# A change to a kernel

A Trainium2 kernel in raw Bass for eight cores. Each change is traced through the code before it is run; then its result is given, and at the end why.

## The inputs

From the reference program:

~~~python
kernel_name = 'mk_conv_seq_d4_conv_nchw512_r2_236206'
~~~

The reference program's inputs, by name, type and shape, before any split over the cores:

~~~text
x: float32 [8, 256, 32, 32]
L0_conv_gn_w: float32 [256]
L0_conv_gn_b: float32 [256]
L0_conv_wq: float32 [256, 256]
L0_conv_bq: float32 [256]
L0_conv_wk: float32 [256, 256]
L0_conv_bk: float32 [256]
L0_conv_wv: float32 [256, 256]
L0_conv_bv: float32 [256]
L0_conv_wp: float32 [256, 256]
L0_conv_bp: float32 [256]
L1_conv_gn_gamma: float32 [256]
L1_conv_gn_beta: float32 [256]
L1_conv_wq: float32 [256, 256]
L1_conv_bq: float32 [256]
L1_conv_wk: float32 [256, 256]
L1_conv_bk: float32 [256]
L1_conv_wv: float32 [256, 256]
L1_conv_bv: float32 [256]
L1_conv_wp: float32 [256, 256]
L1_conv_bp: float32 [256]
L2_conv_Wq: float32 [32, 256]
L2_conv_bq: float32 [32]
L2_conv_Wk: float32 [32, 256]
L2_conv_bk: float32 [32]
L2_conv_Wv: float32 [256, 256]
L2_conv_bv: float32 [256]
L2_conv_gamma: float32 [1]
L3_conv_w_proj: float32 [256, 768]
L3_conv_b_proj: float32 [768]
L3_conv_w_out: float32 [256, 256]
L3_conv_b_out: float32 [256]
~~~

## The kernel

This version passes the check below. Parts that the changes do not touch are left out, as marked.

~~~python
from contextlib import ExitStack
import concourse.bass as bass
from concourse import mybir
F32 = mybir.dt.float32
F32R = mybir.dt.float32r
ALU = mybir.AluOpType
ACT = mybir.ActivationFunctionType
AX_X = mybir.AxisListType.X
CORES = 8
P = 128
C = 256
CT = C // P
N = 1024
NT = N // P
CH = 512
NCH = N // CH
TCH = CH // P
GROUPS = 32
GN_EPS = 1e-6
D = 32
H = 8
HG = P // D
NG = H // HG
ST = 3 * D
SCALE_C = float(C) ** -0.5
SCALE_D = float(D) ** -0.5
DMA = 16
VW = C + 2
# ... lines 29 to 33 left out
SINGLES = NCH * PAIRS
# ... lines 35 to 37 left out
PV_BANK, DEN_BANK, MAX_BANK = 3, 4, 5
MAX_BANKS = 3
SUM_AT = 4
DIVIDE_AT = 3
DIVIDE_PARTS = 4
ROWS_AT = 4
PROJ_AT = 7
# ... lines 45 to 51 stand in the diff
        SMALL[_l, _name] = (len(SMALL) * CT, CT)
_at = len(SMALL) * CT
for _key, _width in (((2, "bv"), CT), ((2, "gamma"), 1), ((2, "bq"), 1), ((2, "bk"), 1), ((3, "b"), 3 * NG), ((3, "b_out"), CT)):
    SMALL[_key] = (_at, _width)
    _at += _width
NS = _at
def build(nc, x, consts, small_dram, w_gn, w2, w3, out):
    ctx = ExitStack()
    with ctx:
        def sb(name, shape, dt=F32):
            return ctx.enter_context(nc.sbuf_tensor(name, shape, dt))
        def sem(name):
            return ctx.enter_context(nc.semaphore(name))
        def sems(name, n):
            return [sem(f"{name}{i}") for i in range(n)]
        banks = ctx.enter_context(nc.psum_tensor("banks", [P, 8, CH], F32))
        xa = sb("xa", [P, CT, N])
        h = sb("h", [P, CT, N])
        h_hi, h_lo = sb("h_hi", [P, CT, N], F32R), sb("h_lo", [P, CT, N], F32R)
        u_hi, u_lo = sb("u_hi", [P, CT, N], F32R), sb("u_lo", [P, CT, N], F32R)
        v_hi, v_lo = sb("v_hi", [P, NT, C], F32R), sb("v_lo", [P, NT, C], F32R)
        PB = 3
        probs = sb("probs", [P, PB, N])
        turned = sb("turned", [P, NCH, 2, NT, CH], F32R)
        q2, k2 = u_hi[0:ST, 0, :], u_hi[0:ST, 1, :]
# ... lines 77 to 91 left out
        ident, gmean = ident_mean[:, 0, :], ident_mean[:, 1, :]
        ones = sb("ones", [P, D])
        bq_wide = sb("bq_wide", [P, 2, CT, P])
        u_b = sb("u_b", [P, 2, CT])
        o_b = sb("o_b", [P, 3, CT])
# ... lines 97 to 103 left out
        gm, dm, vv, ve = (sb(n, [P, CT]) for n in ("gm", "dm", "vv", "ve"))
        neg_half = sb("neg_half", [P, CT])
        neg_one = sb("neg_one", [P, 1])
        neg_scale = sb("neg_scale", [P, 1])
        rstd, gn_s, gn_t = (sb(n, [P, CT]) for n in ("rstd", "gn_s", "gn_t"))
        t_row, row_max, full_max, bias, den, rden = (sb(n, [P, NT]) for n in ("t_row", "row_max", "full_max", "bias", "den", "rden"))
# ... lines 110 to 115 left out
        probs3 = [h.rearrange("p t n -> p (t n)"), probs[:, 0:2, :].rearrange("p b n -> p (b n)"), raw23[:, 0:HG * CH],
                  sb("probs3a", [P, HG * CH]), sb("probs3b", [P, HG * CH])]
        probs3 = [b.rearrange("p (h n) -> p h n", h=HG) for b in probs3]
        heads_raw = probs[:, 2, 0:CH]
        rden3 = sb("rden3", [P, CH])
        rden_turned = sb("rden_turned", [P, CH // D])
# ... lines 122 to 126 left out
        ones_set, set_for_pool, bq_wide_set = sem("ones_set"), sem("set_for_pool"), sem("bq_wide_set")
        uw_made, vw_made, bias_made = sems("uw_made", 2), sems("vw_made", 2), sems("bias_made", 2)
        uw_hi_done, uw_lo_done, vw_hi_done, vw_lo_done = (sems(n, 2) for n in ("uw_hi_done", "uw_lo_done", "vw_hi_done", "vw_lo_done"))
        bias_done = sems("bias_done", 2)
        gamma_done, ob2_done = sem("gamma_done"), sem("ob2_done")
        w2_hi, w2_lo, w3_hi, w3_lo = sem("w2_hi"), sem("w2_lo"), sem("w3_hi"), sem("w3_lo")
        chain = sem("chain")
        stats_made = sem("stats_made")
        mv_made, gmean_made, gvar_in, gvar_made, ve_made, rstd_made, norm_made = (
            sems(n, 2) for n in ("mv_made", "gmean_made", "gvar_in", "gvar_made", "ve_made", "rstd_made", "norm_made"))
        h_made = sems("h_made", 2)
# ... lines 138 to 145 stand in the diff
        first_made, first_done = sem("first_made"), sem("first_done")
        max3_made, max3_done, head_max_made, rows_made, rows_done = (sem(n) for n in ("max3_made", "max3_done", "head_max_made", "rows_made", "rows_done"))
        rows_placed = sems("rows_placed", BLK)
        ring3_full, ring3_free, pv3_made, pv3_copied = sem("ring3_full"), sem("ring3_free"), sem("pv3_made"), sem("pv3_copied")
        sum3_done, sum3_used, den3_made = sem("sum3_done"), sem("sum3_used"), sem("den3_made")
        inverted, heads_div, proj_made, out_done, stored = (sem(n) for n in ("inverted", "heads_div", "proj_made", "out_done", "stored"))
        def tile(t):
            return slice(t * P, (t + 1) * P)
        def chunk(ch):
            return slice(ch * CH, (ch + 1) * CH)
        def pair(first):
            return banks[:, first:first + 2, :].rearrange("p a n -> p (a n)")
        def value_banks(j2):
            return 4 + 2 * (j2 % 2)
        def turned_half(part, it, half):
            return turned[:, it // TCH, part, half * TCH:(half + 1) * TCH, tile(it % TCH)]
        def turn_bank(half):
# ... lines 163 to 177 stand in the diff
            return sum(kind != "v" for kind, _, _ in UNITS[:n])
        def unit_whole(k):
            return probs3[PB3 - 1][:, k % HG, :]
        def stack_of(kind, g, ch):
            n = [k == kind and of == g and ch in chunks for k, of, chunks in STACKS].index(True)
            return stacked[n], 3 * DMA * (HG - POOL_HEADS if n == POOL_STACK else HG)
# ... lines 184 to 256 left out
        def _(pe):
            mm = nc.tensor.matmul
            def mm3(dst, lhs, rhs, first, last):
                for n, (i, j) in enumerate(((0, 0), (0, 1), (1, 0))):
                    ins = mm(dst, lhs[i], rhs[j], start=first and n == 0, stop=last and n == 2)
                return ins
            def halves(both, *at):
                return [b[at] for b in both]
# ... lines 265 to 274 left out
            def make_v_weights(l, t):
                if t == 0:
                    pe.wait_ge(wvp_loaded[l], DMA)
                for m in range(CT):
                    mm(banks[:, VW_BANK + t, 0:C], raw[:, l, 2, m, tile(t)], raw[:, l, 3, m, :], start=m == 0, stop=m == CT - 1)
                for m in range(CT):
                    ins = mm(banks[:, VW_BANK + t, C:VW], raw[:, l, 0, m, tile(t)], col(l, "bk")[:, m:m + 1].to_broadcast([P, VW - C]), start=m == 0, stop=m == CT - 1)
                ins.then_inc(vw_made[l], 1)
# ... lines 283 to 307 left out
            def convolve_u(l, k):
# ... lines 309 to 317 left out
                if l < 2:
# ... lines 319 to 322 left out
                    for t in range(CT):
                        pe.wait_ge(lo_done[l], CT * ch + t + 1)
                        ins = mm(banks[:, k, :], u_w[0][:, t, tile(which)], h_lo[:, t, chunk(ch)], start=False, stop=t == CT - 1)
                else:
                    for t in range(CT):
                        pe.wait_ge(lo_done[l], CT * ch + t + 1)
                        ins = mm3(banks[0:ST, k, :], halves(qk_w2, full, which, t), halves(h_both, full, t, chunk(ch)), t == 0, t == CT - 1)
                ins.then_inc(u_made[l], 1)
            def convolve_values(l, j2):
                if j2 == 0 and l == 2:
                    pe.wait_ge(w2_lo, 2)
                if j2 == 0 and l < 2:
                    pe.wait_ge(vw_lo_done[l], 1)
                if j2 == 1 and l:
                    pe.wait_ge(x_new[l - 1], CT * NCH)
                if j2 >= 2:
                    pe.wait_ge(v_lo_done[l], j2 - 1)
                w, width = (v_w, VW) if l < 2 else (v_w2, C)
                for e in range(2):
                    for t in range(CT):
                        ins = mm3(banks[:, value_banks(j2) + e, 0:width], halves(h_both, full, t, tile(2 * j2 + e)), halves(w, full, t),
                                  t == 0, t == CT - 1)
                ins.then_inc(v_made[l], 1)
            def scores(l, it):
                if it < 2:
                    pe.wait_ge(u_lo_done[l], 4)
                else:
# ... lines 350 to 360 stand in the diff
                for half in range(NCH):
                    if it == 0:
                        pe.wait_ge(v_lo_done[l], 3)
                    else:
                        pe.wait_ge(turned_lo[l], halves_turned(it - 1, half))
                    for j in range(TCH):
                        ins = nc.tensor.transpose(turn_bank(half)[:, j, :], probs[:, it % PB, tile(half * TCH + j)], ident)
                    ins.then_inc(turn_made[l], 1)
            def weigh(l, ch, mt, keys):
                if keys[0] == 0:
                    if mt == 0:
                        pe.wait_ge(turned_lo[l], halves_turned(TCH * (ch + 1) - 1, NCH - 1))
                    if ch == 0:
                        pe.wait_ge(v_lo_done[l], NT // 2)
                    else:
                        pe.wait_ge(x_new[l], mt + 1)
                for jt in keys:
                    ins = mm3(banks[:, 6 + mt, :], halves(v_both, full, jt, tile(mt)), [turned[:, ch, part, jt, :] for part in range(2)],
                              jt == 0, jt == NT - 1)
                if keys[-1] == NT - 1:
# ... lines 381 to 400 stand in the diff
                convolve_values(l, 3)
                for it in range(2, NT):
# ... lines 403 to 425 stand in the diff
            group_variance(0)
            make_u_weights(0)
            make_biases(0)
            attend(0)
            make_v_weights(1, 0)
            group_mean(1)
# ... lines 432 to 438 stand in the diff
                pe.wait_ge(lo_done[3], CT * ((at if kind != "v" else at // 2) + 1))
                if n == 0:
                    pe.wait_ge(w3_lo, 3)
                if BESIDE <= n < 2 * BESIDE:
                    pe.wait_ge(x_new[2], CT + 1 + n - BESIDE)
# ... lines 444 to 448 left out
                if kind == "v":
                    for e in range(2):
                        for t in range(CT):
                            ins = mm3(dst[:, e * C:(e + 1) * C], halves(h_both, full, t, tile(2 * at + e)), halves(w_qkv3, full, 2, t), t == 0, t == CT - 1)
                else:
                    for t in range(CT):
                        ins = mm3(dst, halves(w_qkv3, full, "qk".index(kind), t, tile(g)), halves(h_both, full, t, chunk(at)), t == 0, t == CT - 1)
                ins.then_inc(unit_made, 1)
            def first_maxima(half, t):
                pe.wait_ge(unit_hi, 1 + unit_index("k", 0, half))
                if half or t:
                    pe.wait_ge(first_done, NCH * (half * TCH + t))
                for hd in range(HG):
                    rows = slice(D * hd, D * (hd + 1))
                    ins = mm(banks[:, FIRST_BANK + hd, :], qk3[0][0][0][rows, tile(t)], qk3[0][1][0][rows, chunk(half)], start=True, stop=True)
                    if hd % 2:
                        ins.then_inc(first_made, 1)
            def row_max3(c):
                n, m = 1 + c // SINGLES, c % SINGLES
                hd, t, half = m // (NCH * TCH), m // NCH % TCH, m % NCH
# ... lines 469 to 506 left out
            def weigh3(s):
                n, jt = s // NT, s % NT
# ... lines 509 to 513 left out
                for hd in range(HG):
                    ins = mm(banks[D * hd:D * (hd + 1), PV_BANK, :], v3[:, jt, (n // NCH * HG + hd) * D:(n // NCH * HG + hd + 1) * D],
                             probs3[s % PB3][:, hd, :], start=jt == 0, stop=jt == NT - 1)
                ins.then_inc(pv3_made, 1)
            def add_denominators(s, first, last):
                for hd in range(HG):
                    ins = mm(banks[D * hd:D * (hd + 1), DEN_BANK, :], ones[:, :], probs3[s % PB3][:, hd, :], start=first, stop=last)
                return ins
            def denominators(k):
                n, at = k // (NT // 2), k % (NT // 2)
                pe.wait_ge(sum3_done, k + 1)
                if at == 0 and n:
                    pe.wait_ge(inverted, (DIVIDE_PARTS - 1) * (n - 1) + 1)
                ins = add_denominators(2 * k, at == 0, at == NT // 2 - 1)
                ins.then_inc(sum3_used, 1)
            def project(ch, t, groups):
                pe.wait_ge(heads_div, groups[-1] * NCH + ch + 1)
                if ch:
                    pe.wait_ge(out_done, t + 1)
                elif t == 0:
                    pe.wait_ge(max3_done, (BLK - 1) * SINGLES)
                for group in groups:
# ... lines 536 to 557 stand in the diff
            for c in range(maxima_before(0)):
                row_max3(c)
            for s in range(STEPS3):
                n, jt = s // NT, s % NT
                maxima = list(maxima_by(s))
                for hd in range(HG):
# ... lines 564 to 566 left out
                for c in maxima[HG:]:
# ... lines 568 to 587 left out
        def _(act):
            run = nc.scalar.activation
# ... lines 590 to 594 left out
            def split_v_weights(l):
                act.wait_ge(vw_made[l], CT)
                run(v_w[0][:, :, :], banks[:, VW_BANK:VW_BANK + CT, 0:VW], ACT.Copy).then_inc(vw_hi_done[l], 1)
# ... lines 598 to 601 left out
            def split_input(l, ch, tiles=range(CT)):
                for t in tiles:
                    act.wait_ge(x_new[l - 1], CT * ch + t + 1)
                    run(h_hi[:, t, chunk(ch)], xa[:, t, chunk(ch)], ACT.Copy).then_inc(hi_done[l], 1)
            def split_u(l, k):
                which, ch = k % 2, k // 2
                act.wait_ge(u_made[l], k + 1)
                if l < 2:
                    if k == 0:
                        act.wait_ge(bias_done[l], 1)
                    run(u_hi[:, which, chunk(ch)], banks[:, k, :], ACT.Identity, bias=u_b[:, l, which:which + 1]).then_inc(u_hi_done[l], 1)
                else:
                    run((q2, k2)[which][:, chunk(ch)], banks[0:ST, k, :], ACT.Identity, bias=col(2, ("bq", "bk")[which])[0:ST, :]).then_inc(u_hi_done[l], 1)
            def split_values(l, j2):
                act.wait_ge(v_made[l], j2 + 1)
                first = value_banks(j2)
                run(v_hi[:, 2 * j2:2 * j2 + 2, :], banks[:, first:first + 2, 0:C], ACT.Copy).then_inc(v_hi_done[l], 1)
            def exps(l, it):
# ... lines 620 to 648 stand in the diff
                split_values(l, 3)
                for it in range(2, NT):
                    if it > 2:
                        if it >= LAG[l]:
                            split_turned(l, it - LAG[l])
                        exps(l, it)
                    else:
                        exps(l, it)
                        if it >= LAG[l]:
# ... lines 658 to 663 stand in the diff
            attend(0)
            split_u_weights(1)
            act.wait_ge(w2_loaded, DMA)
            run(qk_w2[0].rearrange("p a t c -> p (a t c)"), raw_qk2, ACT.Copy).then_inc(w2_hi, 1)
            act.wait_ge(gamma_done, 1)
            run(v_w2[0].rearrange("p t c -> p (t c)"), gamma_wv, ACT.Copy).then_inc(w2_hi, 1)
            normalise(1, 0)
            normalise(1, 1)
            attend(1)
            split_input(2, 0)
            act.wait_ge(w3_loaded, DMA)
# ... lines 675 to 682 stand in the diff
                if kind == "v":
                    run(v3[:, 2 * at:2 * at + 2, :].rearrange("p t c -> p (t c)"), unit_bank(n), ACT.Copy).then_inc(unit_hi, 1)
                else:
                    part = "qk".index(kind)
                    run(qk3[g][part][0][:, chunk(at)], unit_bank(n), ACT.Identity, bias=col(3, "b")[:, part * NG + g:part * NG + g + 1]).then_inc(unit_hi, 1)
            def unit_entire(n):
                kind, g, at = UNITS[n]
                if kind == "v":
                    return
                part, k = "qk".index(kind), qk_before(n)
                if k >= HG:
# ... lines 694 to 731 left out
            for s in range(STEPS3):
                n, jt = s // NT, s % NT
# ... lines 734 to 739 left out
        def _(pool):
            tt = nc.gpsimd.tensor_tensor
            pool.wait_ge(set_for_pool, 1)
            pool.wait_ge(small_loaded, DMA)
            for l in range(2):
                tt(bq_wide[:, l, :, :], ones[:, 0:1].unsqueeze(2).to_broadcast([P, CT, P]), col(l, "bq").unsqueeze(2).to_broadcast([P, CT, P]),
                   ALU.mult).then_inc(bq_wide_set, 1)
            def attend(l):
                for it in range(NT):
                    pool.wait_ge(exp_done[l], it + 1)
# ... lines 750 to 763 stand in the diff
                pool.wait_ge(ones_placed, g + 1)
            def unit_low(n):
                kind, g, at = UNITS[n]
                if kind == "v":
# ... lines 768 to 770 left out
                tt(lo[:, chunk(at)], unit_whole(qk_before(n)), hi[:, chunk(at)].bitcast(F32), ALU.subtract).then_inc(unit_lo, 1)
            place_ones(0)
            for n in range(BESIDE):
# ... lines 774 to 797 left out
        def _(dve):
            tt, ts, stt = nc.vector.tensor_tensor, nc.vector.tensor_scalar, nc.vector.scalar_tensor_tensor
            links = [0]
            def link(ins):
                links[0] += 1
                ins.then_inc(chain, 1)
                dve.wait_ge(chain, links[0])
# ... lines 805 to 835 left out
            def split_input(l, ch, tiles=range(CT)):
                for t in tiles:
                    dve.wait_ge(hi_done[l], ch * CT + t + 1)
                    tt(h_lo[:, t, chunk(ch)], xa[:, t, chunk(ch)], h_hi[:, t, chunk(ch)].bitcast(F32), ALU.subtract).then_inc(lo_done[l], 1)
# ... lines 840 to 842 left out
            def split_v_weights(l):
                dve.wait_ge(vw_hi_done[l], 1)
                tt(v_w[1][:, :, :], banks[:, VW_BANK:VW_BANK + CT, 0:VW], v_w[0][:, :, :].bitcast(F32), ALU.subtract).then_inc(vw_lo_done[l], 1)
# ... lines 846 to 852 left out
            def split_u(l, k):
                which, ch = k % 2, k // 2
                dve.wait_ge(u_hi_done[l], k + 1)
                if l < 2:
                    stt(out=u_lo[:, which, chunk(ch)], in0=banks[:, k, :], scalar=u_b[:, l, which:which + 1],
                        in1=u_hi[:, which, chunk(ch)].bitcast(F32), op0=ALU.add, op1=ALU.subtract).then_inc(u_lo_done[l], 1)
                else:
                    rows = (slice(2 * D, 3 * D), slice(D, 2 * D))[which]
                    low = u_hi[rows, which, chunk(ch)]
                    stt(out=low, in0=banks[rows, k, :], scalar=col(2, ("bq", "bk")[which])[rows, :], in1=low.bitcast(F32),
                        op0=ALU.add, op1=ALU.subtract).then_inc(u_lo_done[l], 1)
            def split_values(l, j2):
                first = value_banks(j2)
                dve.wait_ge(v_hi_done[l], j2 + 1)
                if l < 2:
                    ts(t_row[:, 2 * j2:2 * j2 + 2].unsqueeze(2), banks[:, first:first + 2, C:C + 1], t_b[:, l:l + 1], None, ALU.add).then_inc(t_made[l], 1)
                tt(v_lo[:, 2 * j2:2 * j2 + 2, :], banks[:, first:first + 2, 0:C], v_hi[:, 2 * j2:2 * j2 + 2, :].bitcast(F32), ALU.subtract).then_inc(v_lo_done[l], 1)
            def row_maximum(l, it):
# ... lines 871 to 882 stand in the diff
                    tt(turned_half(1, it, half), turn_bank(half), turned_half(0, it, half).bitcast(F32), ALU.subtract).then_inc(turned_lo[l], 1)
            def finish(l, ch, mt):
                dve.wait_ge(acc_made[l], ch * CT + mt + 1)
# ... lines 886 to 924 stand in the diff
            dve.wait_ge(small_loaded, DMA)
            normalise(0)
            split_normalised(0, 0)
            split_u_weights(0)
            keep_biases(0)
            split_normalised(0, 1)
            attend(0)
            dve.wait_ge(x_new[0], CT)
# ... lines 933 to 939 left out
            tt(v_w2[1].rearrange("p t c -> p (t c)"), gamma_wv, v_w2[0].rearrange("p t c -> p (t c)").bitcast(F32), ALU.subtract).then_inc(w2_lo, 1)
            for t in range(CT):
                finish(0, 1, t)
                dve.wait_ge(x_new[0], CT + t + 1)
                statistics(1, [t])
            normalise(1)
            split_normalised(1, 0)
            split_normalised(1, 1)
            attend(1)
            split_input(2, 0)
# ... lines 950 to 961 stand in the diff
                nc.vector.tensor_reduce(half_max[:, n % 2, m // NCH, m % NCH:m % NCH + 1], max_bank(c), AX_X, ALU.max).then_inc(max3_done, 1)
                if m == SINGLES - 1:
                    dve.wait_ge(max3_done, c + 1)
                    join_halves(n)
            def join_halves(n):
                nc.vector.tensor_reduce(head_max[:, n, :], half_max[:, n % 2, :, :], AX_X, ALU.max).then_inc(head_max_made, 1)
            def first_maxima(half, t):
                of_heads = half_max[:, 0, :, half].rearrange("p (h t) -> p h t", h=HG)
                for at in range(0, HG, 2):
                    dve.wait_ge(first_made, NCH * (half * TCH + t) + at // 2 + 1)
                    nc.vector.tensor_reduce(of_heads[:, at:at + 2, t], banks[:, FIRST_BANK + at:FIRST_BANK + at + 2, :], AX_X, ALU.max).then_inc(first_done, 1)
            def invert_denominators(n, part):
# ... lines 974 to 981 left out
                else:
                    dve.wait_ge(inverted, (DIVIDE_PARTS - 1) * n + part)
                    if part == 1:
                        nc.vector.reciprocal(rden_turned[:, :], rden3[:, :].rearrange("p (b d) -> p b d", d=D)[:, :, 0]).then_inc(inverted, 1)
                    else:
                        nc.vector.transpose(rden3[:, :], rden_turned[:, :].unsqueeze(2).to_broadcast([P, CH // D, D])).then_inc(inverted, 1)
            def divide_last():
                n = BLK - 1
                dve.wait_ge(inverted, (DIVIDE_PARTS - 1) * BLK)
                dve.wait_ge(pv3_made, STEPS3)
                tt(heads[:, n // NCH, chunk(n % NCH)], banks[:, PV_BANK, :], rden3[:, :], ALU.mult).then_inc(heads_div, 1)
            def add_projection(ch, t):
# ... lines 994 to 1007 stand in the diff
            join_halves(0)
            for c in range(maxima_before(0)):
                row_max3(c)
            for s in range(STEPS3):
                n, jt = s // NT, s % NT
# ... lines 1013 to 1015 left out
                if n and 0 <= jt - DIVIDE_AT < DIVIDE_PARTS - 1:
                    invert_denominators(n - 1, jt - DIVIDE_AT)
# ... lines 1018 to 1065 left out
~~~

## The check

Each version is built for the chip and then run in the instruction-level simulator with its race detector on. The run must end, and the outputs must be finite and agree with the reference within bounds. A version can fail by a data race, a semaphore race, a deadlock, NaN or inf, wrong values, a read of memory that it has not written, or a refusal by the build. The simulator fills memory that was never written with NaN and refuses most reads of bytes that still belong to an earlier tile. The race detector takes semaphore waits and drains, with what follows from them, as order. Queue order serves between TensorE's matmuls and transposes, except in the row-tile case below; on another engine it does not order a compute instruction's write after an earlier compute instruction's read, whatever the distance. It also counts as data races, when nothing orders them, two engines on one PSUM bank and 32-partition quadrant, reads included; two matmuls from different row tiles of one tiling mode into one bank and quadrant; and two Pool instructions in which different Q7 cores both read or both write the same 16 partitions, the cores being counted from each operand's start partition. A wait on an engine's compute instruction covers its earlier compute instructions. Most reads of SBUF or PSUM bytes last written under another tensor's name are refused, padding included.

## Change 1, to the kernel above

~~~diff
--- before.py
+++ after.py
@@ -45,7 +45,11 @@
 STACKS = [("q", 0, (0,)), ("k", 0, (0,)), ("k", 0, (1,)), ("q", 0, (1,)), ("k", 1, (0, 1)), ("q", 1, (0, 1))]
 POOL_STACK = 3
 POOL_HEADS = 2
-LAG = (2, 2, 3)
+LAG = (2, 2)
+RING2 = (4, 5, 2)
+DEN2_BANK = 3
+PROBS2 = 2 * HG
+LEAD2 = 3
 SMALL = {}
 for _l in range(2):
     for _name in ("gn_w", "gn_b", "bq", "bk", "bv", "bp"):
@@ -138,8 +142,12 @@
         hi_done, lo_done = sems("hi_done", 4), sems("lo_done", 4)
         u_made, u_hi_done, u_lo_done = sems("u_made", 3), sems("u_hi_done", 3), sems("u_lo_done", 3)
         v_made, v_hi_done, v_lo_done, t_made = sems("v_made", 3), sems("v_hi_done", 3), sems("v_lo_done", 3), sems("t_made", 2)
-        s_made, bias_set, exp_done, rden_done, p_done = (sems(n, 3) for n in ("s_made", "bias_set", "exp_done", "rden_done", "p_done"))
-        turn_made, turned_hi, turned_lo = sems("turn_made", 3), sems("turned_hi", 3), sems("turned_lo", 3)
+        s_made, bias_set, exp_done, rden_done, p_done = (sems(n, 2) for n in ("s_made", "bias_set", "exp_done", "rden_done", "p_done"))
+        turn_made, turned_hi, turned_lo = sems("turn_made", 2), sems("turned_hi", 2), sems("turned_lo", 2)
+        max2_made, max2_done, rows2_made, rows2_placed, ones2_placed = (sem(n) for n in ("max2_made", "max2_done", "rows2_made", "rows2_placed", "ones2_placed"))
+        s2_made, p2_hi, p2_lo, fold_set, den2_added = (sem(n) for n in ("s2_made", "p2_hi", "p2_lo", "fold_set", "den2_added"))
+        den2_turned, den2_folded, den2_inverted, rden2_made, weighted2 = (
+            sem(n) for n in ("den2_turned", "den2_folded", "den2_inverted", "rden2_made", "weighted2"))
         acc_made, x_new = sems("acc_made", 3), sems("x_new", 3)
         unit_made, unit_hi, unit_full, unit_lo = sem("unit_made"), sem("unit_hi"), sem("unit_full"), sem("unit_lo")
         stacked, pool_stacked, ones_placed = sems("stacked", len(STACKS)), sem("pool_stacked"), sem("ones_placed")
@@ -163,15 +171,28 @@
             return banks[:, 4 + half, :].rearrange("p (j n) -> p j n", n=P)
         def halves_turned(it, half):
             return NCH * it + half + 1
+        ones2, minus2 = u_hi[ST:ST + 1, 1, :], u_hi[ST:ST + 1, 0, :]
+        q2_max, k2_ones = u_hi[0:ST + 1, 0, :], u_hi[0:ST + 1, 1, :]
+        fold = bq_wide[:, 0, 0, :]
+        def whole2(i):
+            return probs3[(1, 3)[i % PROBS2 // HG]][:, i % HG, :]
+        def ring2(i):
+            return banks[:, RING2[i % len(RING2)], :]
+        def acc2(ch, mt):
+            return banks[:, (6, 0)[ch] + mt, :]
+        def max2_pair(it):
+            return pair(2 * (it % 2) if it < TCH else 0)
+        def weight2(part, i):
+            return turned[:, i // NT, part, i % NT, :]
         VW_BANK = 4
         UNITS = [("q", 0, 0), ("k", 0, 0), ("v", 0, 0), ("v", 0, 1), ("k", 0, 1), ("q", 0, 1),
                  ("q", 1, 0), ("k", 1, 0), ("v", 0, 2), ("v", 0, 3), ("k", 1, 1), ("q", 1, 1)]
-        UNIT_BANKS = (0, 1, 6, 7)
+        UNIT_BANKS = (6, 7, 0, 1)
         BESIDE = 2
         LATE = 1
         FIRST_BANK = 2
-        START3 = [("unit", 2), ("unit", 3), ("unit", 4), ("unit", 5), ("first", 0), ("unit", 6), ("first", 1), ("unit", 7), ("first", 2),
-                  ("unit", 8), ("first", 3), ("unit", 9), ("unit", 10)]
+        START3 = [("unit", 2), ("first", 2), ("unit", 3), ("first", 3), ("unit", 4), ("unit", 5), ("first", 4), ("unit", 6), ("first", 5), ("unit", 7),
+                  ("first", 6), ("unit", 8), ("first", 7), ("unit", 9), ("unit", 10)]
         def unit_bank(n):
             return banks[:, UNIT_BANKS[n % len(UNIT_BANKS)], :]
         def qk_before(n):
@@ -350,11 +371,8 @@
                     pe.wait_ge(exp_done[l], it - 1)
                 for half in range(NCH):
                     dst = banks[:, 2 * (it % 2) + half, :]
-                    if l == 2:
-                        ins = mm(dst, q2[:, tile(it)], k2[:, chunk(half)], start=True, stop=True)
-                    else:
-                        for t in range(CT):
-                            ins = mm3(dst, halves(u_both, full, t, tile(it)), halves(h_both, full, t, chunk(half)), t == 0, t == CT - 1)
+                    for t in range(CT):
+                        ins = mm3(dst, halves(u_both, full, t, tile(it)), halves(h_both, full, t, chunk(half)), t == 0, t == CT - 1)
                 ins.then_inc(s_made[l], 1)
             def turn(l, it):
                 pe.wait_ge(p_done[l], it + 1)
@@ -381,20 +399,12 @@
                     ins.then_inc(acc_made[l], 1)
             def attend(l):
                 all_keys, early, late = range(NT), range(NT // 2), range(NT // 2, NT)
-                if l < 2:
-                    for k in range(4):
-                        convolve_u(l, k)
-                        if l == 0 and k < CT:
-                            make_v_weights(0, k)
-                    convolve_values(l, 0)
-                    convolve_values(l, 1)
-                else:
-                    convolve_u(l, 0)
-                    convolve_u(l, 1)
-                    convolve_values(l, 0)
-                    convolve_values(l, 1)
-                    convolve_u(l, 2)
-                    convolve_u(l, 3)
+                for k in range(4):
+                    convolve_u(l, k)
+                    if l == 0 and k < CT:
+                        make_v_weights(0, k)
+                convolve_values(l, 0)
+                convolve_values(l, 1)
                 scores(l, 0)
                 scores(l, 1)
                 convolve_values(l, 2)
@@ -403,23 +413,63 @@
                     scores(l, it)
                     if it >= LAG[l]:
                         turn(l, it - LAG[l])
-                if l < 2:
-                    weigh(l, 0, 0, all_keys)
-                    turn(l, NT - 2)
-                else:
-                    weigh(l, 0, 0, early)
-                    turn(l, NT - 3)
-                    weigh(l, 0, 0, late)
-                    turn(l, NT - 2)
+                weigh(l, 0, 0, all_keys)
+                turn(l, NT - 2)
                 weigh(l, 0, 1, early)
                 turn(l, NT - 1)
                 weigh(l, 0, 1, late)
                 if l == 0:
                     make_u_weights(1)
                     make_biases(1)
-                if l < 2:
-                    weigh(l, 1, 0, all_keys)
-                    weigh(l, 1, 1, all_keys)
+                weigh(l, 1, 0, all_keys)
+                weigh(l, 1, 1, all_keys)
+            def row_max2(it):
+                if it == 0:
+                    pe.wait_ge(u_lo_done[2], 4)
+                if it == TCH:
+                    pe.wait_ge(rows2_placed, 1)
+                if it >= 2:
+                    pe.wait_ge(max2_done, it - 1 if it < TCH else it)
+                for half in range(NCH):
+                    ins = mm(max2_pair(it)[:, chunk(half)], q2[:, tile(it)], k2[:, chunk(half)], start=True, stop=True)
+                ins.then_inc(max2_made, 1)
+            def turn_max2(ch):
+                pe.wait_ge(max2_done, TCH * (ch + 1))
+                for t in range(TCH):
+                    it = TCH * ch + t
+                    ins = mm(banks[ST:ST + 1, 0, tile(t)], row_max[:, it:it + 1], ident, start=True, stop=True)
+                ins.then_inc(rows2_made, 1)
+            def score2(i):
+                pe.wait_ge(rows2_placed, i // NT + 1)
+                if i == 0:
+                    pe.wait_ge(ones2_placed, 1)
+                    pe.wait_ge(v_lo_done[2], 3)
+                    pe.wait_ge(max2_done, TCH)
+                if i >= len(RING2):
+                    pe.wait_ge(p2_hi, i - len(RING2) + 1)
+                mm(ring2(i), k2_ones[:, tile(i % NT)], q2_max[:, chunk(i // NT)], start=True, stop=True).then_inc(s2_made, 1)
+            def weigh2(ch, mt, keys):
+                if keys[0] == 0:
+                    pe.wait_ge(v_lo_done[2], NT // 2)
+                    if ch:
+                        pe.wait_ge(rows2_placed, NCH)
+                for jt in keys:
+                    i = ch * NT + jt
+                    pe.wait_ge(p2_lo, i + 1)
+                    ins = mm3(acc2(ch, mt), halves(v_both, full, jt, tile(mt)), [weight2(part, i) for part in range(2)], jt == 0, jt == NT - 1)
+                if keys[-1] == NT - 1:
+                    ins.then_inc(acc_made[2], 1)
+            def denominators2(ch, part):
+                if ch:
+                    pe.wait_ge(den2_inverted, ch)
+                pe.wait_ge(p2_hi, ch * NT + (part + 1) * HG)
+                for a in range(HG):
+                    ins = mm(banks[D * a:D * (a + 1), DEN2_BANK, :], ones[:, :], whole2(ch * NT + part * HG + a), start=part == 0, stop=part == 1)
+                ins.then_inc(den2_added, 1)
+            def fold_denominators2(ch):
+                pe.wait_ge(den2_turned, ch + 1)
+                pe.wait_ge(fold_set, 1)
+                mm(banks[:, DEN2_BANK, 0:CH // D], fold, rden3[:, :].rearrange("p (b d) -> p b d", d=D)[:, :, 0], start=True, stop=True).then_inc(den2_folded, 1)
             pe.wait_ge(consts_loaded, DMA)
             pe.wait_ge(small_loaded, DMA)
             group_mean(0)
@@ -432,7 +482,42 @@
             group_variance(1)
             make_v_weights(1, 1)
             attend(1)
-            attend(2)
+            for k in range(4):
+                convolve_u(2, k)
+            convolve_values(2, 0)
+            convolve_values(2, 1)
+            row_max2(0)
+            row_max2(1)
+            convolve_values(2, 2)
+            row_max2(2)
+            row_max2(3)
+            turn_max2(0)
+            convolve_values(2, 3)
+            for i in range(LEAD2):
+                score2(i)
+            for jt in range(NT):
+                if jt < TCH:
+                    row_max2(TCH + jt)
+                elif jt == TCH:
+                    turn_max2(1)
+                weigh2(0, 0, range(jt, jt + 1))
+                weigh2(0, 1, range(jt, jt + 1))
+                score2(jt + LEAD2)
+                if jt == TCH - 1:
+                    denominators2(0, 0)
+            denominators2(0, 1)
+            for jt in range(TCH):
+                weigh2(1, 0, range(jt, jt + 1))
+                weigh2(1, 1, range(jt, jt + 1))
+                score2(NT + jt + LEAD2)
+                if jt == 1:
+                    fold_denominators2(0)
+            for jt in range(TCH, NT):
+                weigh2(1, 0, range(jt, jt + 1))
+                if NT + jt + LEAD2 < 2 * NT:
+                    score2(NT + jt + LEAD2)
+            denominators2(1, 0)
+            denominators2(1, 1)
             def convolve3(n):
                 kind, g, at = UNITS[n]
                 dst = unit_bank(n)
@@ -536,22 +621,19 @@
                     ins = mm(proj_bank(t), out_w[:, group, tile(t)], heads[:, group, chunk(ch)], start=group == 0, stop=group == NG - 1)
                 if groups[-1] == NG - 1:
                     ins.then_inc(proj_made, 1)
-            weigh(2, 1, 0, range(NT // 2))
-            for n in range(BESIDE):
-                convolve3(n)
-            weigh(2, 1, 0, range(NT // 2, NT))
+            convolve3(0)
+            fold_denominators2(1)
+            convolve3(1)
+            weigh2(1, 1, range(TCH, NT - 1))
+            pe.wait_ge(den2_inverted, NCH)
             first_maxima(0, 0)
-            weigh(2, 1, 1, range(3))
+            weigh2(1, 1, range(NT - 1, NT))
             first_maxima(0, 1)
-            weigh(2, 1, 1, range(3, 6))
-            first_maxima(0, 2)
-            weigh(2, 1, 1, range(6, NT))
-            first_maxima(0, 3)
             for what, n in START3:
                 if what == "unit":
                     convolve3(n)
                 else:
-                    first_maxima(1, n)
+                    first_maxima(n // TCH, n % TCH)
             turn_max3(0)
             for n in range(len(UNITS) - LATE, len(UNITS)):
                 convolve3(n)
@@ -620,29 +702,21 @@
                 act.wait_ge(bias_set[l], it + 1)
                 if it >= PB:
                     act.wait_ge(turn_made[l], halves_turned(it - PB, NCH - 1))
-                run(probs[:, it % PB, :], pair(2 * (it % 2)), ACT.Exp, bias=bias[:, it:it + 1], scale=SCALE_C if l < 2 else 1.0,
+                run(probs[:, it % PB, :], pair(2 * (it % 2)), ACT.Exp, bias=bias[:, it:it + 1], scale=SCALE_C,
                     accum_out=den[:, it:it + 1]).then_inc(exp_done[l], 1)
             def split_turned(l, it):
                 for half in range(NCH):
                     act.wait_ge(turn_made[l], halves_turned(it, half))
                     run(turned_half(0, it, half), turn_bank(half), ACT.Copy).then_inc(turned_hi[l], 1)
             def attend(l):
-                if l < 2:
-                    if l:
+                if l:
+                    split_v_weights(l)
+                for k in range(4):
+                    split_u(l, k)
+                    if l == 0 and k == 1:
                         split_v_weights(l)
-                    for k in range(4):
-                        split_u(l, k)
-                        if l == 0 and k == 1:
-                            split_v_weights(l)
-                    split_values(l, 0)
-                    split_values(l, 1)
-                else:
-                    split_u(l, 0)
-                    split_u(l, 1)
-                    split_values(l, 0)
-                    split_values(l, 1)
-                    split_u(l, 2)
-                    split_u(l, 3)
+                split_values(l, 0)
+                split_values(l, 1)
                 exps(l, 0)
                 split_values(l, 2)
                 exps(l, 1)
@@ -658,6 +732,16 @@
                             split_turned(l, it - LAG[l])
                 for it in range(NT - LAG[l], NT):
                     split_turned(l, it)
+            def place_rows2(ch):
+                act.wait_ge(rows2_made, ch + 1)
+                run(minus2[:, chunk(ch)], banks[ST:ST + 1, 0, :], ACT.Copy, scale=-1.0).then_inc(rows2_placed, 1)
+            def exp2(i):
+                act.wait_ge(s2_made, i + 1)
+                if i >= PROBS2:
+                    act.wait_ge(p2_lo, i - PROBS2 + 1)
+                    act.wait_ge(den2_added, (i - PROBS2) // HG + 1)
+                run(whole2(i), ring2(i), ACT.Exp)
+                run(weight2(0, i), ring2(i), ACT.Exp).then_inc(p2_hi, 1)
             normalise(0, 0)
             split_u_weights(0)
             normalise(0, 1)
@@ -675,8 +759,18 @@
             for part in range(3):
                 run(w_qkv3[0][:, part], raw3[:, part], ACT.Copy).then_inc(w3_hi, 1)
             split_input(2, 1)
-            attend(2)
-            split_input(3, 0)
+            for k in range(4):
+                split_u(2, k)
+            for j2 in range(3):
+                split_values(2, j2)
+            place_rows2(0)
+            split_values(2, 3)
+            for i in range(2 * NT):
+                if i == NT:
+                    place_rows2(1)
+                exp2(i)
+                if i == NT + NT - 3:
+                    split_input(3, 0)
             def unit_high(n):
                 kind, g, at = UNITS[n]
                 act.wait_ge(unit_made, n + 1)
@@ -750,14 +844,16 @@
                     tt(rden[:, it:it + 1], den[:, it:it + 1], neg_one[:, :], ALU.pow).then_inc(rden_done[l], 1)
                     pool.wait_ge(rden_done[l], it + 1)
                     tt(probs[:, it % PB, :], probs[:, it % PB, :], rden[:, it:it + 1].to_broadcast([P, N]), ALU.mult).then_inc(p_done[l], 1)
-            for l in range(3):
-                if l < 2:
-                    pool.wait_ge(ve_made[l], 1)
-                    tt(rstd[:, :], ve[:, :], neg_half[:, :], ALU.pow).then_inc(rstd_made[l], 1)
+            for l in range(2):
+                pool.wait_ge(ve_made[l], 1)
+                tt(rstd[:, :], ve[:, :], neg_half[:, :], ALU.pow).then_inc(rstd_made[l], 1)
                 if l == 0:
                     pool.wait_ge(w2_loaded, DMA)
                     tt(gamma_wv, raw_v2, col(2, "gamma").to_broadcast([P, CT * C]), ALU.mult).then_inc(gamma_done, 1)
                 attend(l)
+            pool.wait_ge(p_done[1], NT)
+            nc.gpsimd.memset(ones2.bitcast(F32), 1.0).then_inc(ones2_placed, 1)
+            pool.wait_ge(ones2_placed, 1)
             def place_ones(g):
                 pool.wait_ge(acc_made[2], CT * (g + 1))
                 nc.gpsimd.memset(stacks[g][1][ST:ST + 1, :, :].bitcast(F32), 1.0).then_inc(ones_placed, 1)
@@ -871,12 +967,9 @@
                 at = slice(it, it + 1)
                 dve.wait_ge(s_made[l], it + 1)
                 link(nc.vector.tensor_reduce(row_max[:, at], pair(2 * (it % 2)), AX_X, ALU.max))
-                if l < 2:
-                    dve.wait_ge(t_made[l], it // 2 + 1)
-                    link(tt(full_max[:, at], row_max[:, at], t_row[:, at], ALU.add))
-                    stt(out=bias[:, at], in0=full_max[:, at], scalar=t_row[:, at], in1=neg_scale[:, :], op0=ALU.subtract, op1=ALU.mult).then_inc(bias_set[l], 1)
-                else:
-                    ts(bias[:, at], row_max[:, at], -1.0, None, ALU.mult).then_inc(bias_set[l], 1)
+                dve.wait_ge(t_made[l], it // 2 + 1)
+                link(tt(full_max[:, at], row_max[:, at], t_row[:, at], ALU.add))
+                stt(out=bias[:, at], in0=full_max[:, at], scalar=t_row[:, at], in1=neg_scale[:, :], op0=ALU.subtract, op1=ALU.mult).then_inc(bias_set[l], 1)
             def split_turned(l, it):
                 for half in range(NCH):
                     dve.wait_ge(turned_hi[l], halves_turned(it, half))
@@ -886,39 +979,51 @@
                 stt(out=xa[:, mt, chunk(ch)], in0=banks[:, 6 + mt, :], scalar=o_b[:, l, mt:mt + 1], in1=xa[:, mt, chunk(ch)],
                     op0=ALU.add, op1=ALU.add).then_inc(x_new[l], 1)
             def attend(l):
-                if l < 2:
-                    if l:
+                if l:
+                    split_v_weights(l)
+                for k in range(4):
+                    split_u(l, k)
+                    if l == 0 and k == 1:
                         split_v_weights(l)
-                    for k in range(4):
-                        split_u(l, k)
-                        if l == 0 and k == 1:
-                            split_v_weights(l)
-                    split_values(l, 0)
-                    split_values(l, 1)
-                else:
-                    split_u(l, 0)
-                    split_u(l, 1)
-                    split_values(l, 0)
-                    split_values(l, 1)
-                    split_u(l, 2)
-                    split_u(l, 3)
+                split_values(l, 0)
+                split_values(l, 1)
                 row_maximum(l, 0)
                 row_maximum(l, 1)
                 split_values(l, 2)
-                if l < 2:
-                    split_values(l, 3)
+                split_values(l, 3)
                 for it in range(2, NT):
                     row_maximum(l, it)
-                    if l == 2 and it == 2:
-                        split_values(l, 3)
                     if it >= LAG[l]:
                         split_turned(l, it - LAG[l])
-                if l == 2:
-                    split_turned(l, NT - 3)
                 finish(l, 0, 0)
                 split_turned(l, NT - 2)
                 split_turned(l, NT - 1)
                 finish(l, 0, 1)
+            def set_fold():
+                of_ident = ident.rearrange("p (a r) -> p r a", a=P // D)
+                link(nc.vector.tensor_reduce(fold[:, 0:D], of_ident, AX_X, ALU.add))
+                nc.vector.tensor_copy(fold[:, D:P].rearrange("p (a r) -> p a r", r=D), fold[:, 0:D].unsqueeze(1).to_broadcast([P, P // D - 1, D])).then_inc(fold_set, 1)
+            def row_max2(it):
+                dve.wait_ge(max2_made, it + 1)
+                nc.vector.tensor_reduce(row_max[:, it:it + 1], max2_pair(it), AX_X, ALU.max).then_inc(max2_done, 1)
+            def low2(i):
+                dve.wait_ge(p2_hi, i + 1)
+                tt(weight2(1, i), whole2(i), weight2(0, i).bitcast(F32), ALU.subtract).then_inc(p2_lo, 1)
+            def turn_denominators2(ch):
+                dve.wait_ge(den2_added, NT // HG * (ch + 1))
+                nc.vector.transpose(rden3[:, :], banks[:, DEN2_BANK, :]).then_inc(den2_turned, 1)
+            def invert_denominators2(ch):
+                dve.wait_ge(den2_folded, ch + 1)
+                nc.vector.reciprocal(rden_turned[:, :], banks[:, DEN2_BANK, 0:CH // D]).then_inc(den2_inverted, 1)
+                dve.wait_ge(den2_inverted, ch + 1)
+                nc.vector.transpose(rden3[:, :], rden_turned[:, :].unsqueeze(2).to_broadcast([P, CH // D, D])).then_inc(rden2_made, 1)
+            def finish2(ch, mt):
+                dve.wait_ge(rden2_made, ch + 1)
+                dve.wait_ge(acc_made[2], CT * ch + mt + 1)
+                tt(h[:, mt, chunk(ch)], acc2(ch, mt), rden3[:, :], ALU.mult).then_inc(weighted2, 1)
+                dve.wait_ge(weighted2, CT * ch + mt + 1)
+                stt(out=xa[:, mt, chunk(ch)], in0=h[:, mt, chunk(ch)], scalar=o_b[:, 2, mt:mt + 1], in1=xa[:, mt, chunk(ch)],
+                    op0=ALU.add, op1=ALU.add).then_inc(x_new[2], 1)
             for ch in range(NCH):
                 dve.wait_ge(x_loaded[ch], DMA * CT)
                 statistics(ch)
@@ -950,12 +1055,34 @@
             for part in range(3):
                 dve.wait_ge(w3_hi, part + 1)
                 tt(w_qkv3[1][:, part], raw3[:, part], w_qkv3[0][:, part].bitcast(F32), ALU.subtract).then_inc(w3_lo, 1)
+            set_fold()
             finish(1, 1, 0)
             finish(1, 1, 1)
             split_input(2, 1)
             dve.wait_ge(ob2_done, 1)
-            attend(2)
-            split_input(3, 0)
+            for k in range(4):
+                split_u(2, k)
+            row_max2(0)
+            split_values(2, 0)
+            row_max2(1)
+            split_values(2, 1)
+            row_max2(2)
+            row_max2(3)
+            split_values(2, 2)
+            split_values(2, 3)
+            for i in range(2 * NT):
+                low2(i)
+                if i < TCH:
+                    row_max2(TCH + i)
+                if i == NT:
+                    turn_denominators2(0)
+                if i == NT + 1:
+                    invert_denominators2(0)
+                if i == NT + 2:
+                    finish2(0, 0)
+                    finish2(0, 1)
+                if i == 2 * NT - 3:
+                    split_input(3, 0)
             def row_max3(c):
                 n, m = 1 + c // SINGLES, c % SINGLES
                 dve.wait_ge(max3_made, c + 1)
@@ -994,14 +1121,15 @@
                 dve.wait_ge(proj_made, ch * CT + t + 1)
                 stt(out=xa[:, t, chunk(ch)], in0=proj_bank(t), scalar=out_b[:, t:t + 1], in1=xa[:, t, chunk(ch)],
                     op0=ALU.add, op1=ALU.add).then_inc(out_done, 1)
+            turn_denominators2(1)
+            invert_denominators2(1)
+            finish2(1, 0)
             first_maxima(0, 0)
-            finish(2, 1, 0)
-            first_maxima(0, 1)
-            first_maxima(0, 2)
-            finish(2, 1, 1)
+            finish2(1, 1)
             dve.wait_ge(lo_done[3], CT + 1)
             split_input(3, 1, [1])
-            first_maxima(0, 3)
+            for t in range(1, TCH):
+                first_maxima(0, t)
             for t in range(TCH):
                 first_maxima(1, t)
             dve.wait_ge(first_done, 2 * NCH * TCH)
~~~

### Trace

1. Hunks in order.
 - Constants: `LAG` loses layer 2. `RING2 = (4, 5, 2)`, `DEN2_BANK = 3`, `PROBS2 = 8` and `LEAD2 = 3` are new.
 - Semaphores: eight arrays go from 3 to 2 entries and fifteen single ones are added.
 - Views: row 96 of `u_hi` (`ones2`, `minus2`), `fold` in `bq_wide`, `whole2` in `probs3[1]` and `probs3[3]`, `weight2` in `turned`, `acc2` in banks 6, 7, 0, 1. `UNIT_BANKS` is rotated and `START3` reordered.
 - PE: layer 2 becomes row maxima, transposed scores, weighing and denominators. The start of attention 3 is rearranged.
 - ACT: `place_rows2`, `exp2`, and `split_input(3, 0)` moved inside the loop.
 - Pool: layer 2 scaling goes, a memset of `ones2` comes.
 - DVE: `set_fold`, `row_max2`, `low2`, the denominator chain, `finish2`, reordered first maxima.

2. Semaphores: eight arrays lose one entry each and fifteen are added, net +7. The full count cannot be formed from the printed lines. No new SBUF tensor appears.

3. Is row 96 written before it is read, and free when written? Pool waits `p_done[1] >= 8` before the memset. Each scale follows `exp_done[1]`, which follows `s_made[1]`, so layer 1's reads of `u_hi` are over. That wait also separates the memset (core 0 counted from partition 96) from the preceding 128-partition Pool writes, and `ones2_placed` is waited afterwards by Pool and by `score2(0)`. `minus2` is written by ACT after `rows2_made`, and `score2` waits `rows2_placed >= i // NT + 1`. The splits write only rows 0..95. All 97 rows have a writer under the name `u_hi`.

4. Is the arithmetic right? `score2` gives out[key, query] = k·q + 1·(-max). `turn_max2` gives `row_max`ᵀ·ident, [1, 128] at partition 96, a legal column tile. Rounding of -max to F32R is one common shift per query and cancels between numerator and denominator.

5. Banks 0..3 at the start. `row_max2(0)` waits `u_lo_done[2] >= 4`, which frees the convolved banks. it=2 (banks 0, 1) waits `max2_done >= 1`, and it=3 waits 2. `turn_max2(0)` waits 4 and writes bank 0. `row_max2(4)` waits `rows2_placed >= 1` and `max2_done >= 4`, it=5 waits 5, it=7 waits 7. `turn_max2(1)` waits 8. `weigh2(1, ...)` on banks 0, 1 waits `rows2_placed >= 2`, so both DVE and ACT have left them.

6. Ring banks. `value_banks` uses 4, 5 for j2=0, 2 and 6, 7 for 1, 3. `score2(0)` waits `v_lo_done[2] >= 3` and `max2_done >= 4`, so banks 4, 5, 2 are free. i=3 waits `p2_hi >= 1`, i=15 waits 13. Both exps of `exp2` read the bank and the second increments, so the wait covers both. `low2` reads SBUF only. `weigh2(0, ...)` on 6, 7 waits `v_lo_done[2] >= 4`.

7. Buffers of `exp2`. i=8 rewrites `whole2(0)` after `p2_lo >= 1` and `den2_added >= 1`; i=12 waits `p2_lo >= 5`, `den2_added >= 2`; i=15 waits 8 and 2. Slots 0..3 are read by denominators part 0, 4..7 by part 1, matching. Layer 1's transposes of `probs` and reads of `turned` lie earlier on PE than the scores whose `s2_made` ACT waits.

8. Can the queues lock? PE at jt=3 runs `denominators2(0, 0)` on `p2_hi >= 4`. At jt=4 `turn_max2(1)` needs `max2_done` 8, which DVE reaches after `low2(3)`. Then `score2(7)` feeds `exp2(7)`, and ACT reaches `place_rows2(1)`. `score2(8)` at jt=5 waits `rows2_placed` 2 and gets it. DVE at i=8 does `low2(8)` and then waits `den2_added >= 2`, given after PE's jt=7. PE's `fold_denominators2(0)` comes after `weigh2` of index 9, needing `p2_lo >= 10`; DVE performs `low2(9)` before `invert_denominators2(0)`. At i=13 ACT waits `x_new[2]` 1 and 2, which DVE gave at i=10. No cycle.

9. Denominator chain. Group a holds the sums of i=a and a+4 in its own quadrant; per the Trainium skill's PSUM page the clear by the start flag is per bank and quadrant, so four groups coexist. The 32×32 transpose gives `rden3[32a+r, 32b+d]` = den_a[32b+r]. `fold[p, m]` is 1 where p%32 == m%32, so the product is the total in [128, 16]. Reciprocal and the broadcast transpose give 1/den[32b+r] in column 32b+r on every partition. The numbers are right.

10. Reuse in that chain. `den2_turned` precedes the fold's write to bank 3, `den2_folded` precedes the reciprocal, and `den2_inverted` precedes both the next `denominators2(1, 0)` and the second transpose. Is `rden3` rewritten for ch=1 under an unfinished DVE read? `finish2(0, 1)` waits `weighted2 >= 2`, which closes it; `rden_turned` is closed by `rden2_made >= 1`.

11. `fold` overwrites layer 0's `bq_wide`, last read by layer 0 matmuls; DVE has waited on later PE work. `link` orders the reduce before the copy, and `fold_set` precedes PE. `h` in `finish2` is written on SBUF long after layer 1's splits, which later PE results waited by DVE cover.

12. Start of attention 3. Units 0, 1 use banks 6, 7 and wait `lo_done[3] >= 2`, which implies `x_new[2] >= 2`, so `finish2(0, *)` has read them. Units 2, 3 use banks 0, 1 and wait `x_new[2]` 3 and 4, each after its `finish2(1, *)`. `first_maxima(0, 0)` uses 2..5: ACT's ring reads are covered by `p2_hi >= 16` in `denominators2(1, *)`, bank 3 by `den2_inverted >= 2`. `weigh2(1, 1)` covers keys 0..3, 4..6, 7, one start and one stop.

13. Does the new order with first maxima lock? DVE does `finish2(1, 0)`, first (0,0), `finish2(1, 1)`, the split, then (0,1). PE's `("first", 2)` waits `first_done >= 4`, so DVE must pass `lo_done[3] >= 3` and `hi_done[3] >= 4`. These need `x_new[2]` from before, and ACT must not wait for unit 3 first; ACT's order there is in lines left out. First indices 4..7 need `unit_hi >= 5`, and unit 4 stands ahead of them.

14. Stacks: `place_ones(g)` waits `acc_made[2]` 2 and 4, and the order of the four accumulator increments is unchanged. Where the stacks lie is left out. Units 0 and 1 come after the last `score2`, so a reuse of `u_hi` by them is ordered.

15. Weighing: nothing printed fails. The riskiest new access is the reuse of bank 3 and `rden3` between accumulate, transpose, fold and reciprocal, closed by `pe.wait_ge(den2_inverted, ch)` and `dve.wait_ge(weighted2, CT * ch + mt + 1)`. The remaining doubt is the unseen ACT order of step 13. The forecast is a pass.

Verdict before the run: it passes the check (chance of passing: 82 in 100).

### Result

The version passed the check. It also gave the right result on a Trainium2 chip.

## Why change 1 passed

A near version failed with a data race:

~~~text
RaceCondition: Serialization hazard (Pool instruction with Q7 core 6 writing SBUF partitions 96-111 then Pool instruction with Q7 core 0 writing SBUF partitions 96-111): the earlier instruction is Pool instruction #42 and engine Pool is only synchronized with Pool instructions through #41 when the current instruction issues; two Q7 cores both reading, or both writing, the same 16 SBUF partitions at the same time can corrupt data and hang the Pool engine (seen on trn2 hardware). Make the Pool engine wait for the earlier instruction's completion before it issues the current one.
Earlier instruction:
[cut]
~~~

From that version to this one:

~~~diff
--- before.py
+++ after.py
@@ -852,6 +852,7 @@
                     tt(gamma_wv, raw_v2, col(2, "gamma").to_broadcast([P, CT * C]), ALU.mult).then_inc(gamma_done, 1)
                 attend(l)
-            pool.wait_ge(s_made[1], NT)
+            pool.wait_ge(p_done[1], NT)
             nc.gpsimd.memset(ones2.bitcast(F32), 1.0).then_inc(ones2_placed, 1)
+            pool.wait_ge(ones2_placed, 1)
             def place_ones(g):
                 pool.wait_ge(acc_made[2], CT * (g + 1))
~~~

The place that could most easily have broken is the new memset of `ones2`, row 96 of `u_hi`, directly behind layer 1's last scaling on Pool. `tt(probs[:, it % PB, :], ...)` spans 128 partitions, so Q7 core 6 writes partitions 96-111. The memset's operand starts at partition 96, so core 0 serves that same group. Different bytes do not help: the message's rule is that two cores must not both write the same 16 partitions at once, and the Trainium skill says consecutive Pool instructions are no barrier between cores.

`pool.wait_ge(p_done[1], NT)` waits for that scaling itself. It also covers PE's reads of `u_hi`, since the last scaling follows `exp_done[1]` and so `s_made[1]`.

The near version waited `s_made[1]` instead, a PE count that says nothing about the Pool scaling. Its message has core 6 writing 96-111, then core 0, with Pool synchronized only through #41. Instruction #42 is likely the last scaling: `pool.wait_ge(rden_done[l], it + 1)` covers the instruction before it and nothing covered the scaling. The near version also lacked `pool.wait_ge(ones2_placed, 1)` after the memset; a version missing only that line was not run. `score2(0)` has its own wait on `ones2_placed`. The passing version also gave the right result on a chip.

The trace in hindsight. The forecast was right. Step 3 decided it: it placed the memset's core 0 at partition 96 against the preceding 128-partition Pool writes and closed the pair with `p_done[1] >= 8`. That is exactly the pair the near version lost. Recounted and found correct: +7 semaphores, the waits of `score2` and `exp2` at i=3, 8, 12 and 15, `x_new[2]` 3 and 4 for units 2 and 3, and `first_done >= 4`. Steps 2, 13 and 14 touched left-out lines: the full semaphore count, ACT's order at the start of attention 3, and where the stacks lie. The pass settles these for the check. Step 15 ranked bank 3 and `rden3` as riskiest and did not name the Pool pair there, though step 3 had closed it.

To carry over. When a Pool instruction on a sub-range of partitions is added beside full-width Pool instructions, count the Q7 cores from each operand's start partition and look for a Pool wait on the earlier Pool instruction or on a later Pool compute instruction, or an explicit drain. A wait on another engine's earlier count does not cover it.
